# A change to a kernel

A Trainium2 kernel in raw Bass. Each change is traced through the code before it is run; then its result is given, and at the end why.

## The kernel

This version passes the check below. Parts that the changes do not touch are left out, as marked.

~~~python
import numpy as np
import concourse.bass as bass
from concourse import mybir
from contextlib import ExitStack
F32, BF16, I32, U32 = mybir.dt.float32, mybir.dt.bfloat16, mybir.dt.int32, mybir.dt.uint32
F32R = mybir.dt.float32r
ALU, ACT, AX = mybir.AluOpType, mybir.ActivationFunctionType, mybir.AxisListType
P = 128
L, D, H, DH = 1024, 256, 16, 16
DC = D // P
G = 4
HALF = 512
KC = L // P
UPB = H // G
STEPS = (L // HALF) * KC
SPB = UPB * STEPS
LEAD = STEPS + 10
NPART, NTERM = 2, 3
Q_RUNS, K_RUNS = ((0, 0, 1), (1, 0, 2)), ((0, 0, 2), (2, 0, 1))
ROWS = NTERM * DH
# ... lines 21 to 24 left out
NSTK = 3
NBR, NAR, NPR = 3, 2, 3
# ... lines 27 to 30 left out
NE, HID, NG, TOPK = 32, 128, 2, 2
RSQRT_SEED = 0x5F3759DF
def n_tiles(tokens):
    return (tokens * TOPK + NE * (P - 1)) // P
def const_layout(tiles):
    at, out = 0, {}
    for name, width in (("ident", P), ("tri", P), ("iota", max(tiles, P)),
                        ("scan", NG * NE * KC), ("pid", 1)):
        out[name] = (at, width)
        at += width
    return out, at
def schedule(nb):
    b_jobs, a_jobs = {}, {}
    put = lambda jobs, t, *job: jobs.setdefault(t, []).append(job)
    for b in range(nb):
# ... lines 46 to 52 stand in the diff
        for i in range(KC):
# ... lines 54 to 62 stand in the diff
QUARTER = L // QUARTERS
# ... lines 64 to 79 stand in the diff
    for t in range(first, steps_end):
        if 0 <= t < n_steps:
            for j in HEADS:
                b_no[("S", t, j)] = nb_all
                nb_all += 1
        for job in b_jobs.get(t, []):
            b_no[job] = nb_all
            nb_all += 1
        if 0 <= t + LEAD < n_steps:
            a_no[("A", t + LEAD)] = na_all
            na_all += 2
        for job in a_jobs.get(t, []):
            a_no[job] = na_all
            na_all += 1
    with ExitStack() as ctx:
        sb = lambda name, shape, dt=F32: ctx.enter_context(nc.sbuf_tensor(name + "_sb", shape, dt))
        ps = lambda name, shape: ctx.enter_context(nc.psum_tensor(name, shape, F32))
        sem = lambda name: ctx.enter_context(nc.semaphore(name))
        x_t = sb("x_t", [P, DC, L])
# ... lines 99 to 101 left out
        trig = sb("trig", [P, 2, L])
        router = sb("router", [P, DC, NG * NE])
        feat_qk = sb("feat_qk", [P, 2, L])
        feat = [feat_qk[:, i, :] for i in range(2)]
        swapped = sb("swapped", [P, L])
        parts = [sb(f"parts_{n}", [P, NPART, L]) for n in "qk"]
        x1_t = parts[0][:, :, :].rearrange("p n l -> p (n l)").rearrange("p (t c q) -> p t c q", c=DC, q=P)
        q_stack = [sb(f"q_stack{i}", [P, PAIRS_U, L]) for i in range(NSTK)]
        k_stack = [sb(f"k_stack{i}", [P, PAIRS_U, L]) for i in range(NSTK)]
# ... lines 111 to 116 left out
        o_feat = [sb(f"o_feat{i}", [P, DC, L]) for i in range(2)]
        o_den = sb("o_den", [P, DC, L])
        listed = keep["listed"]
        den = sb("den", [P, H * L // P])
# ... lines 121 to 123 left out
        logits = sb("logits", [P, KC * NG, NE])
# ... lines 125 to 129 left out
        hot = [sb(f"hot{i}", [P, NG, KC, NE], BF16) for i in range(TOPK)]
        totals, incl = (sb(n, [P, NG * NE * KC]) for n in ("totals", "incl"))
        rank_of = logits[:, :, :].rearrange("p a e -> p (a e)")
# ... lines 133 to 138 left out
        s_bfill, s_bdrain = sem("b_filled"), sem("b_drained")
        s_afill, s_adrain = sem("a_filled"), sem("a_drained")
        s_pv, s_ocp = sem("pv_done"), sem("o_copied")
        s_den = sem("den_moved")
        s_oraw = sem("o_raw_out")
        s_swap, s_parts = sem("swapped_in"), sem("parts_out")
        s_pool, s_mask = sem("pool_step"), sem("upper_parts_made")
        s_stack = [sem(f"stack_in{i}") for i in range(NSTK)]
        s_mrow = sem("max_rows_in")
        s_max, s_recip, s_norm = sem("max_parts_made"), sem("reciprocals_made"), sem("norm_step")
        s_scaled = sem("rows_scaled")
        s_top, s_route, s_rank = sem("top2_step"), sem("route_step"), sem("rank_step")
        s_x1 = sem("x1_out")
        s_eexp = sem("router_exp")
        s_blank, s_cleared = sem("blank_out"), sem("list_cleared")
        s_list = keep["s_list"]
        block = ctx.enter_context(nc.Block())
# ... lines 156 to 172 stand in the diff
            pool_no[(name, args)] = count
            count += {"split": SPLIT_STEPS, "bias_y": 1, "norm_o": 2 * DC, "choose": 0, "rank_sums": 0, "list": 0}[name]
        norm_o_done = lambda b: pool_no[("norm_o", (b,))] + 2 * DC
        split_done = lambda n: pool_no[("split", divmod(n, DC))] + SPLIT_STEPS
        def rotate(eng, b, c, which):
            at = pool_no[("split", (b, c))] + 3 * which
            n = b * DC + c
            f = feat[which]
            eng.wait_ge(s_bdrain, b_no[("QK"[which], b, c, QUARTERS - 1)] + 1)
            eng.wait_ge(s_swap, 16 * 2 * (2 * n + which + 1))
            eng.tensor_tensor(f[:, :], f[:, :], trig[:, 0, :], ALU.mult).then_inc(s_pool, 1)
            eng.tensor_tensor(swapped[:, :], swapped[:, :], trig[:, 1, :], ALU.mult).then_inc(s_pool, 1)
            eng.wait_ge(s_pool, at + 2)
            eng.tensor_tensor(f[:, :], f[:, :], swapped[:, :], ALU.add).then_inc(s_pool, 1)
        def lower(eng, b, c, which):
            n = b * DC + c
            eng.wait_ge(s_mask, 2 * n + which + 1)
            if n:
                eng.wait_ge(s_parts, 16 * 2 * n)
            eng.tensor_tensor(parts[which][:, 1, :], feat[which][:, :], parts[which][:, 0, :],
                              ALU.subtract).then_inc(s_pool, 1)
        def upper(vec, b, c, which):
# ... lines 195 to 201 stand in the diff
                              ALU.bitwise_and).then_inc(s_mask, 1)
        def norm_o(eng, b):
            at = pool_no[("norm_o", (b,))]
            eng.wait_ge(s_oraw, 16 * (G + 1) * UPB * (b + 1))
            eng.wait_ge(s_den, 16 * (2 + H) * (b + 1))
            for c in range(DC):
                o = o_feat[b % 2][:, c, :]
                eng.tensor_tensor(o, o, o_den[:, c, :], ALU.mult).then_inc(s_pool, 1)
                eng.wait_ge(s_pool, at + 2 * c + 1)
                eng.tensor_scalar(o, o, bias[:, 2, c:c + 1], None, ALU.add).then_inc(s_pool, 1)
        def choose(pool, b):
            n = KC * NG
# ... lines 214 to 217 left out
            pool.tensor_scalar(keep["weight"][:, 0, :, tile], by(denom[:, :]), 0.5, None, ALU.mult).then_inc(s_route, 1)
            for kk in range(TOPK):
                pool.tensor_copy(keep["expert"][:, kk, :, tile], by(top_idx[:, :, kk])).then_inc(s_route, 1)
            pool.wait_ge(s_route, at + 5)
            pool.tensor_tensor(keep["weight"][:, 1, :, tile], by(exps[:, n * NE:]),
                               keep["weight"][:, 0, :, tile], ALU.mult).then_inc(s_route, 1)
        def rank_sums(pool, b):
# ... lines 225 to 231 left out
            pool.tensor_tensor(get(totals[:, :]), get(totals[:, :]),
                              keep["count"][:, :, :].unsqueeze(3).to_broadcast([P, NG, NE, KC]), ALU.add).then_inc(s_rank, 1)
            pool.wait_ge(s_rank, at + 4)
            pool.tensor_tensor(keep["count"][:, :, :], keep["count"][:, :, :],
# ... lines 236 to 243 left out
        def _(sp):
            sp.dma_start(x_t[:, :, :], dram["x_t"][0]).then_inc(s_xt, 16)
            for dst, src in ((w_q, "w_q"), (bias, "bias"), (w_k, "w_k"), (consts, "consts"), (trig, "trig"), (w_v, "w_v"),
                             (w_o, "w_o"), (bo_row, "bo_row"), (router, "router")):
                sp.dma_start(dst[:], dram[src][:]).then_inc(s_par, 16)
            def swap(b, c, which):
                sp.wait_ge(s_bdrain, b_no[("QK"[which], b, c, QUARTERS - 1)] + 1)
# ... lines 251 to 256 left out
            def parts_out(b, c, which):
# ... lines 258 to 261 left out
            def stack(u):
# ... lines 263 to 265 left out
                if u >= NSTK:
                    sp.wait_ge(s_bfill, b_no[("S", STEPS * (u - NSTK + 1) - 1, HEADS[-1])] + 1)
                sp.wait_ge(s_ones, 2 * NSTK)
                for stk, which, runs in ((q_stack, 0, Q_RUNS), (k_stack, 1, K_RUNS)):
                    src = dram["parts"][b * DC + c, which].rearrange("t (r j) l -> (t r) j l", j=2 * G)
                    for side in range(2):
                        head = (g % 2) * G + side
                        for term, part, n in runs:
                            lo = side * SIDE + term * DH
                            sp.dma_start(stk[u % NSTK][lo:lo + n * DH, :, :],
                                         src[part * DH:(part + n) * DH, head:head + G - 1:2, :]
                                         ).then_inc(s_stack[u % NSTK], 16)
            def max_row(u):
                sp.wait_ge(s_bdrain, b_no[("M", u)] + 1)
# ... lines 280 to 286 left out
            def o_out(u):
                b, g = divmod(u, UPB)
                sp.wait_ge(s_ocp, 2 * (u + 1))
                if g == 0 and b >= 2:
                    sp.wait_ge(s_afill, a_no[("O", b - 2, KC - 1)] + 1)
# ... lines 292 to 303 left out
            def den_out(b):
# ... lines 305 to 309 left out
                for h in range(H):
                    lo = h % (P // DH) * DH
                    sp.dma_start(o_den[lo:lo + DH, h * DH // P, :],
                                 dram["inv"][b, h:h + 1, :].to_broadcast([DH, L])).then_inc(s_den, 16)
            def blank(i):
                tiles = dram["rows"].rearrange("(t p) w -> p t w", p=P)[:, i * BLANK:min((i + 1) * BLANK, n_tiles(nb * L)), :]
                if i == 0:
                    sp.wait_ge(s_ones, 2 * NSTK + 4)
                    sp.dma_start(dram["list"].rearrange("(p a w) o -> p a (w o)", p=P, w=D),
                                 keep["blank"][:, 0:D].bitcast(I32).unsqueeze(1).to_broadcast([P, NE * nb * L // (P * D), D])
                                 ).then_inc(s_cleared, 16)
                sp.dma_start(tiles, keep["blank"][:, :].unsqueeze(1).to_broadcast([P, tiles.shape[1], D + 2])
                             ).then_inc(s_blank, 16)
            def next_x(b):
                sp.wait_ge(s_bfill, max(b_no[("K", b - 1, 1, QUARTERS - 1)], b_no[("V", b - 1, KC - 1)]) + 1)
                sp.dma_start(x_t[:, :, :], dram["x_t"][b]).then_inc(s_xt, 16)
            def residual(b):
                if b:
                    sp.wait_ge(s_x1, 16 * b)
                    sp.wait_ge(s_bfill, b_no[("T", b - 1, KC // 2 - 1)] + 1)
                sp.dma_start(y[:, :, :], dram["x"][b]).then_inc(s_y, 16)
            def x1_out(b):
                sp.wait_ge(s_scaled, KC * (b + 1))
                sp.dma_start(dram["x1"][b * L:(b + 1) * L, :].rearrange("(t p) d -> p t d", p=P),
                             y[:, :, :]).then_inc(s_x1, 16)
            turns = []
            for i in range(n_blank):
                turns.append(((i + 1) * (n_steps - 8) / (n_blank + 1) + 0.5, 9, blank, (i,)))
            for b in range(nb):
                for c in range(DC):
# ... lines 340 to 354 stand in the diff
                turns.append((STEPS * u - 6, 2, max_row, (u,)))
                turns.append((STEPS * (u + 1) + 2, 3, o_out, (u,)))
            turns.sort(key=lambda x: (x[0], x[1]))
            for _, _, transfer, args in turns:
                transfer(*args)
            sp.wait_ge(s_x1, 16 * nb)
            sp.wait_ge(s_blank, 16 * n_blank)
            sp.wait_ge(s_cleared, 16)
        @block.gpsimd
        def _(pool):
            for i in range(NSTK):
                for n, lo in enumerate((SIDE // 2, SIDE + SIDE // 2)):
# ... lines 367 to 374 left out
            pool.memset(keep["blank"][:, :], 0.0).then_inc(s_ones, 1)
            pool.wait_ge(s_ones, 2 * NSTK + 4)
            pool.wait_ge(s_par, 16 * 9)
            for _, name, args in pool_order:
# ... lines 379 to 385 left out
                elif name == "bias_y":
                    b, = args
                    pool.wait_ge(s_y, 16 * (b + 1))
                    pool.tensor_tensor(y[:, :, :], y[:, :, :], bo_row[:, :].unsqueeze(1).to_broadcast([P, KC, D]),
                                       ALU.add).then_inc(s_pool, 1)
                elif name == "norm_o" and args != (nb - 1,):
                    norm_o(pool, *args)
                elif name == "choose":
                    choose(pool, *args)
                elif name == "rank_sums":
                    rank_sums(pool, *args)
                elif name == "list":
# ... lines 398 to 404 stand in the diff
            def arrived():
                filled[0] += 1
                act.wait_ge(s_bfill, filled[0])
                return ps_b[(filled[0] - 1) % NBR]
            def features(which, b, c, q):
                src = arrived()
                if (b, c) == (0, 0):
                    act.wait_ge(s_par, 16 * 9)
                elif q == 0:
                    act.wait_ge(s_pool, split_done(b * DC + c - 1))
                act.activation(feat[which][:, q * QUARTER:(q + 1) * QUARTER], src[:, 0:QUARTER], ACT.Identity,
                               bias=bias[:, which, c:c + 1]).then_inc(s_bdrain, 1)
            def values(b, i):
                src = arrived()
                if b >= 2:
                    act.wait_ge(s_pv, SPB * (b - 1))
                act.activation(v_sb[b % 2][:, i * H * VW:(i + 1) * H * VW].rearrange("p (h d) -> p h d", d=VW)[:, :, 0:DH],
                               src[:, 0:D].rearrange("p (h d) -> p h d", d=DH), ACT.Copy).then_inc(s_bdrain, 1)
            def columns(b, i):
# ... lines 424 to 430 stand in the diff
                src = arrived()
                if u:
                    act.wait_ge(s_mrow, 16 * 2 * NPART * u)
                act.activation(max_rows[:, :], src[0:G * KC * NPART, 0:P], ACT.Copy).then_inc(s_bdrain, 1)
            for t in range(first, steps_end):
                if 0 <= t < n_steps:
                    for j in HEADS:
                        src = arrived()
                        if t >= NPR:
                            act.wait_ge(s_pv, t - NPR + 1)
                        act.activation(probs[t % NPR][:, j, :], src[:, :], ACT.Exp,
                                       scale=float(DH) ** -0.5).then_inc(s_bdrain, 1)
                n = t - PV_LAG
                if 0 <= n < n_steps and n % KC == KC - 1:
                    done = n // KC
                    act.wait_ge(s_pv, n + 1)
                    if done >= 2 and done % 2 == 0:
                        act.wait_ge(s_oraw, 16 * (G + 1) * (done // 2))
                    act.activation(o_raw[:, done % 2, :], ps_o[:, :], ACT.Copy).then_inc(s_ocp, 1)
                for name, *args in b_jobs.get(t, []):
                    if name in ("Q", "K"):
                        features("QK".index(name), *args)
                    elif name == "V":
                        values(*args)
                    elif name == "T":
                        columns(*args)
# ... lines 457 to 469 stand in the diff
        def _(pe):
            b_next, a_next = [0], [0]
            def b_tile():
                n = b_next[0]
                b_next[0] += 1
                if n >= NBR:
                    pe.wait_ge(s_bdrain, n - NBR + 1)
                return ps_b[n % NBR]
            def a_tile():
                n = a_next[0]
                a_next[0] += 1
                if n >= NAR:
                    pe.wait_ge(s_adrain, n - NAR + 1)
                return ps_a[n % NAR]
            def features(which, b, c, q):
# ... lines 485 to 489 left out
                for dc in range(DC):
                    ins = pe.matmul(out[:, 0:QUARTER], w[:, dc, c * P:(c + 1) * P], x_t[:, dc, q * QUARTER:(q + 1) * QUARTER],
                                    start=dc == 0, stop=dc == DC - 1)
                ins.then_inc(s_bfill, 1)
            def values(b, i):
                out = b_tile()
                for dc in range(DC):
                    ins = pe.matmul(out[:, 0:D], x_t[:, dc, i * P:(i + 1) * P], w_v[:, dc, :],
                                    start=dc == 0, stop=dc == DC - 1)
                ins.then_inc(s_bfill, 1)
            def columns(b, i):
                out = b_tile()
                pe.wait_ge(s_scaled, KC * (b + 1))
                for a in range(2):
                    for dc in range(DC):
                        at = (a * DC + dc) * P
                        ins = pe.transpose(out[:, at:at + P], y[:, 2 * i + a, dc * P:(dc + 1) * P], con("ident"))
                ins.then_inc(s_bfill, 1)
            def maxima_rows(u):
                out = b_tile()
                pe.wait_ge(s_max, MAX_STEPS * (u + 1))
                pe.transpose(out[0:G * KC * NPART, 0:P], max_parts[:, :, :, :].rearrange("p s i n -> p (s i n)"),
                             con("ident")).then_inc(s_bfill, 1)
            def project_out(b, i):
                out = a_tile()
                pe.wait_ge(s_pool, norm_o_done(b))
                for c in range(DC):
# ... lines 517 to 528 stand in the diff
                out = a_tile()
                pe.wait_ge(s_route, ROUTE_STEPS * (b + 1))
                for half, lhs in enumerate((ones_bf, tri_bf)):
                    for kk in range(TOPK):
                        ins = pe.matmul(out[:, half, :], lhs[:, :], hot[kk][:, :, :, :].rearrange("p g t e -> p (g t e)"),
                                        start=kk == 0, stop=kk == TOPK - 1)
                ins.then_inc(s_afill, 1)
            def score_t(t, j):
                u, s = divmod(t, STEPS)
                qh, kc = divmod(s, KC)
                lo, jj = j % 2 * SIDE, j // 2
                out = b_tile()
# ... lines 541 to 545 left out
            def score(ta, side, kh, out):
                u, i = divmod(ta, STEPS)
# ... lines 548 to 551 left out
                ins = pe.matmul(out[:, kh, :], q_stack[u % NSTK][lo:lo + ROWS, jj, qt * P:(qt + 1) * P].bitcast(F32R),
                                k_stack[u % NSTK][lo:lo + ROWS, jj, kh * HALF:(kh + 1) * HALF].bitcast(F32R),
                                start=True, stop=True)
                if kh == 1:
                    ins.then_inc(s_afill, 1)
            def pv(t):
                u, s = divmod(t, STEPS)
                b, g = divmod(u, UPB)
                kc = s % KC
                pe.wait_ge(s_bdrain, b_no[("S", t, HEADS[-1])] + 1)
                if t % SPB == 0:
                    pe.wait_ge(s_bdrain, b_no[("V", b, KC - 1)] + 1)
# ... lines 564 to 566 left out
                for j in range(G):
                    at = (kc * H + g * G + j) * VW
                    ins = pe.matmul(ps_o[32 * j:32 * j + 32, :], v[:, at:at + 32], probs[t % NPR][:, j, :],
                                    start=kc == 0, stop=kc == KC - 1)
                ins.then_inc(s_pv, 1)
            pe.wait_ge(s_ones, 2 * NSTK + 3)
            pe.wait_ge(s_set, 2)
            for t in range(first, steps_end):
                ta = t + LEAD
                in_a, in_b = 0 <= ta < n_steps, 0 <= t < n_steps
                for k in range(2):
# ... lines 578 to 583 left out
                    if k == 0 and 0 <= t - PV_LAG < n_steps:
                        pv(t - PV_LAG)
                for name, *args in b_jobs.get(t, []):
# ... lines 587 to 590 left out
                    elif name == "T":
# ... lines 592 to 594 left out
                for name, *args in a_jobs.get(t, []):
                    if name == "O":
                        project_out(*args)
                    elif name == "L":
                        route(*args)
                    else:
                        count(*args)
        @block.vector
        def _(vec):
            filled = [0]
            def arrived():
                filled[0] += 1
                vec.wait_ge(s_afill, filled[0])
                return ps_a[(filled[0] - 1) % NAR]
            def add_heads(b, i):
# ... lines 610 to 618 stand in the diff
                                src[:, 0, :].rearrange("p (g t e) -> p g t e", g=NG, t=KC)).then_inc(s_rank, 1)
                vec.tensor_copy(rank_of[:, :], src[:, 1, :]).then_inc(s_adrain, 1)
            def split_max(u):
                vec.wait_ge(s_adrain, a_no[("A", STEPS * (u + 1) - 1)] + 2)
                if u:
                    vec.wait_ge(s_bfill, b_no[("M", u - 1)] + 1)
                vec.tensor_scalar(max_parts[:, :, 0, :].bitcast(I32), maxima[u % 2][:, :, :].bitcast(I32), TOP12, None,
                                  ALU.bitwise_and).then_inc(s_max, 1)
                vec.wait_ge(s_max, MAX_STEPS * u + 1)
                vec.tensor_tensor(max_parts[:, :, 1, :], maxima[u % 2][:, :, :], max_parts[:, :, 0, :],
                                  ALU.subtract).then_inc(s_max, 1)
                yield 2
            def split_upper(b, c, which):
                upper(vec, b, c, which)
                yield 0
            def recip(b):
                vec.wait_ge(s_den, 16 * ((2 + H) * b + 1))
                vec.reciprocal(den[:, :], den[:, :]).then_inc(s_recip, 1)
                yield 6
            def norm(b):
                at = NORM_STEPS * b
                vec.wait_ge(s_adrain, a_no[("O", b, KC - 1)] + 1)
                for i in range(KC):
                    vec.bn_stats(stats[:, i, :], y[:, i, :]).then_inc(s_norm, 1)
                    yield 3
                vec.wait_ge(s_norm, at + KC)
                for i in range(KC):
                    vec.bn_aggr(mean_var[:, i, :], stats[:, i, :]).then_inc(s_norm, 1)
                    yield 1
                vec.wait_ge(s_norm, at + 2 * KC)
                yield from inverse_root(vec, s_norm, at + 2 * KC, mean_var[:, :, 1], rstd, half_var, newton)
                vec.wait_ge(s_norm, at + 2 * KC + 12)
                vec.scalar_tensor_tensor(shift[:, :], mean_var[:, :, 0], -1.0, rstd[:, :], ALU.mult, ALU.mult).then_inc(s_norm, 1)
                yield 1
# ... lines 653 to 659 stand in the diff
                vec.wait_ge(s_top, at + n)
                vec.tensor_tensor(shifted[:, 0:n * NE].rearrange("p (a e) -> p a e", e=NE), logits[:, :, :],
                                  top_val[:, :, 0:1].to_broadcast([P, n, NE]), ALU.subtract).then_inc(s_top, 1)
                yield 6
                vec.tensor_tensor(shifted[:, n * NE:], top_val[:, :, 1], top_val[:, :, 0], ALU.subtract).then_inc(s_top, 1)
                yield 1
                for i in range(n):
                    vec.max_index(top_idx[:, i, :], top_val[:, i, :], logits[:, i, :]).then_inc(s_top, 1)
                    yield 1
            def route(b):
                n = KC * NG
                at = ROUTE_STEPS * b
                vec.wait_ge(s_eexp, b + 1)
                vec.tensor_reduce(denom[:, :], exps[:, 0:n * NE].rearrange("p (a e) -> p a e", e=NE), AX.X, ALU.add).then_inc(s_route, 1)
                yield 6
                vec.wait_ge(s_route, at + 1)
                vec.reciprocal(denom[:, :], denom[:, :]).then_inc(s_route, 1)
                yield 1
            def marks(b):
                tile = slice(b * KC, (b + 1) * KC)
                vec.wait_ge(s_route, ROUTE_STEPS * b + 6)
                for kk in range(TOPK):
                    vec.tensor_tensor(hot[kk][:, :, :, :],
                                      con("iota")[:, 0:NE].unsqueeze(1).unsqueeze(1).to_broadcast([P, NG, KC, NE]),
                                      keep["expert"][:, kk, :, tile].unsqueeze(3).to_broadcast([P, NG, KC, NE]),
                                      ALU.is_equal).then_inc(s_route, 1)
                    yield 6
            def ranks(b):
                at = RANK_STEPS * b
                vec.wait_ge(s_rank, at + 1)
                vec.wait_ge(s_adrain, a_no[("R", b)] + 1)
                vec.tensor_tensor_scan(incl[:, :], con("scan"), totals[:, :], 0.0, ALU.mult, ALU.add).then_inc(s_rank, 1)
                yield 6
            def ranks_of_choices(b):
                at = RANK_STEPS * b
                tile = slice(b * KC, (b + 1) * KC)
                rr = rank_of[:, :].rearrange("p (g t e) -> p g t e", g=NG, t=KC)
                ii = incl[:, :].rearrange("p (g t e) -> p g t e", g=NG, t=KC)
                vec.wait_ge(s_rank, at + 8)
                vec.tensor_reduce(keep["rank"][:, 0, :, tile], ii, AX.X, ALU.add).then_inc(s_rank, 1)
                yield 6
                vec.tensor_reduce(keep["rank"][:, 1, :, tile], rr, AX.X, ALU.add).then_inc(s_rank, 1)
                yield 6
                vec.wait_ge(s_rank, at + 10)
                if b:
                    vec.wait_ge(s_list, 16 * TOPK * KC * b)
                vec.scalar_tensor_tensor(listed[:, :, :], keep["expert"][:, :, 0, tile], float(nb * L),
                                         keep["rank"][:, :, 0, tile], ALU.mult, ALU.add).then_inc(s_rank, 1)
                yield 1
            chores = [(STEPS * u - 10, 0, split_max(u)) for u in range(n_units)]
# ... lines 710 to 719 stand in the diff
                    ready = [x for x in chores if x[0] <= t and (room > 0 or x[1] == 0)]
                    if not ready:
                        break
                    chore = min(ready, key=lambda x: (x[1] != 0, x[0]))
                    cost = next(chore[2], None)
                    if cost is None:
                        chores.remove(chore)
                    else:
                        room -= cost
            vec.wait_ge(s_par, 16 * 9)
            vec.memset(keep["count"][:, :, :], 0.0).then_inc(s_set, 1)
            vec.tensor_scalar(keep["token"][:, :], con("iota")[:, 0:nb * KC], float(P), con("pid"), ALU.mult,
# ... lines 732 to 739 left out
            for t in range(first, steps_end):
                if t == n_steps + 7:
# ... lines 742 to 744 left out
                if 0 <= ta < n_steps:
                    u, i = divmod(ta, STEPS)
                    if i == 0 and u >= 2:
                        vec.wait_ge(s_max, MAX_STEPS * (u - 1))
                    for k in range(2):
                        src = arrived()
                        vec.tensor_reduce(maxima[u % 2][:, 1 - k, i:i + 1], src[:, :, :].rearrange("p a q -> p (a q)"), AX.X,
                                          ALU.max).then_inc(s_adrain, 1)
                between(t)
                for name, *args in a_jobs.get(t, []):
                    if name == "O":
                        add_heads(*args)
                    elif name == "L":
                        take_logits(*args)
                    else:
                        take_counts(*args)
            for _, _, chore in sorted(chores, key=lambda x: x[0]):
# ... lines 762 to 782 left out
def tables(tiles):
    cols, width = const_layout(tiles)
    out = np.zeros((P, width), np.float32)
    trig = np.zeros((P, 2, L), np.float32)
    put = lambda name, v: out.__setitem__((slice(None), slice(cols[name][0], cols[name][0] + cols[name][1])), v)
    inv_freq = (np.float32(1.0) / np.float32(10000.0) ** (np.arange(0, DH, 2, dtype=np.float32) / np.float32(DH))).astype(np.float32)
    angle = (np.arange(L, dtype=np.float32)[:, None] * inv_freq[None, :]).astype(np.float32).T
# ... lines 790 to 792 left out
    put("ident", np.eye(P, dtype=np.float32))
    put("tri", np.triu(np.ones((P, P), np.float32), 1))
    put("iota", np.arange(cols["iota"][1], dtype=np.float32)[None, :])
    put("scan", (np.arange(NG * NE * KC) % KC != 0).astype(np.float32)[None, :])
    put("pid", np.arange(P, dtype=np.float32)[:, None])
    return out, trig
def host_arrays(inp, nb):
# ... lines 800 to 802 left out
    out = {
        "x_t": np.ascontiguousarray(x.transpose(0, 2, 1).reshape(nb, DC, P, L).transpose(0, 2, 1, 3)),
        "x": np.ascontiguousarray(x.reshape(nb, KC, P, D).transpose(0, 2, 1, 3)),
        "w_q": chunks(inp["attn_Wq"].T[:, by_dim]),
        "w_k": chunks(inp["attn_Wk"].T[:, by_dim]),
        "w_v": chunks(inp["attn_Wv"].T),
        "w_o": chunks(inp["attn_Wo"].T),
        "bias": np.ascontiguousarray(np.stack([inp["attn_bq"][by_dim], inp["attn_bk"][by_dim], inp["attn_bv"]])
                                     .reshape(3, DC, P).transpose(2, 0, 1)),
        "bo_row": np.ascontiguousarray(np.broadcast_to(inp["attn_bo"][None, :], (P, D))),
        "router": chunks(np.concatenate([inp["ffn_router_w0"], inp["ffn_router_w1"]], axis=1)),
    }
    out["consts"], out["trig"] = tables(n_tiles(nb * L))
    by_chunk = lambda w: w.reshape(NE, DC, P, HID).transpose(2, 0, 1, 3)
    for g in range(NG):
        out[f"w_gu{g}"] = np.ascontiguousarray(np.stack([by_chunk(inp[f"ffn_wg{g}"]), by_chunk(inp[f"ffn_wu{g}"])], axis=3))
        out[f"w_d{g}"] = np.ascontiguousarray(inp[f"ffn_wd{g}"].transpose(1, 0, 2))
    return out
def expert_phase(nc, nb, dram, keep, cols):
    tokens = nb * L
# ... lines 823 to 825 left out
    NXG, NXT, NY, NXS, NID = 6, 3, 4, 4, 11
    NC = TOPK * NXS
    ACC_STEP = 10
    CHORE = 4
    PAIRS = TOPK * TT
# ... lines 831 to 840 left out
    with ExitStack() as ctx:
        sb = lambda name, shape, dt=F32: ctx.enter_context(nc.sbuf_tensor(name + "_sb", shape, dt))
        ps = lambda name, shape: ctx.enter_context(nc.psum_tensor(name, shape, F32))
        sem = lambda name: ctx.enter_context(nc.semaphore(name))
        consts = keep["consts"]
# ... lines 846 to 850 left out
        spread = [sb(f"spread{i}", [P, TOPK, D + 2]) for i in range(NXS)]
        meta = sb("meta", [P, TT, TOPK, 2])
# ... lines 853 to 859 left out
        back = [spread[i // TOPK][:, i % TOPK, 0:D] for i in range(NC)]
        NB = min(TT, NE * DC * 2 * HID // (TOPK * D))
        last = w_gu[1][:, 0:NB * TOPK * D].rearrange("p (n k d) -> p n k d", n=NB, k=TOPK)
# ... lines 863 to 871 left out
        pos_f = sb("pos_f", [P, TOPK, TT])
        pos = sb("pos", [P, TOPK, NG, TT], I32)
# ... lines 874 to 904 left out
        s_scales, s_fin, s_out = sem("scales_ready"), sem("normalised"), keep["s_out"]
# ... lines 906 to 921 left out
        def spread_out(eng, t):
            if t >= 0:
                eng.wait_ge(s_list[t % NXS], 16 * TOPK * (t // NXS + 1))
        def load_ids(sp, n):
            if n == 0:
                sp.wait_ge(s_owner, 1)
                sp.wait_ge(keep["s_list"], 16 * TOPK * KC * nb)
# ... lines 929 to 932 left out
            sp.dma_start(ids[:, n:n + 1], dram["list"][bass.ds(at, P), :]).then_inc(s_ids[n % NID], 16)
        def load_spread(sp, t):
            spread_out(sp, t - NXS)
            sp.dma_start(spread[t % NXS][:, :, 0:D],
                         dram["x1"][t * P:(t + 1) * P, :].unsqueeze(1).to_broadcast([P, TOPK, D])).then_inc(s_xs[t % NXS], 16)
# ... lines 938 to 945 left out
        def load_last(sp, t):
            if t >= NB:
                sp.wait_ge(s_add, PAIRS + t - NB + 1)
            lo = NT * P + t * P * TOPK
            sp.dma_start(last[:, t % NB, :, :],
                         dram["y"][1][lo:lo + P * TOPK, :].rearrange("(p k) d -> p k d", k=TOPK)).then_inc(s_last[t % NB], 16)
# ... lines 952 to 959 left out
        adds = [(0, t, kk) for t in range(TT) for kk in range(TOPK)]
        @block.sync
        def _(sp):
# ... lines 963 to 969 left out
            for n in range(N):
# ... lines 971 to 988 left out
                for b in range(nb):
                    if n == NT + 2 + ACC_STEP * b:
                        if b == 0:
                            sp.wait_ge(s_gu, NT)
                        sp.dma_start(acc[:, b * KC:(b + 1) * KC, :],
                                     dram["x1"][b * L:(b + 1) * L, :].rearrange("(t p) d -> p t d", p=P)).then_inc(s_acc[b], 16)
# ... lines 995 to 998 left out
        def _(pool):
# ... lines 1000 to 1005 left out
            def spread_rows(t):
                pool.wait_ge(s_xs[t % NXS], 16 * (t // NXS + 1))
                pool.wait_ge(s_meta, t + 1)
                for kk in range(TOPK):
                    pool.indirect_dma_start(dram["rows"], bass.IndirectOffsetOnAxis(ap=pos[:, kk, 1, t:t + 1], axis=0),
                                            spread[t % NXS][:, kk, :], None).then_inc(s_list[t % NXS], 16)
# ... lines 1012 to 1015 left out
            def fetch(a):
                g, t, kk = adds[a]
# ... lines 1018 to 1023 left out
                pool.indirect_dma_start(back[a % NC], None, dram["y"][g],
                                        bass.IndirectOffsetOnAxis(ap=pos[:, kk, g, t:t + 1], axis=0)).then_inc(s_back[a % NC], 16)
            list_tokens(pool, nb - 1, dram, keep)
# ... lines 1027 to 1066 left out
        def _(pe):
# ... lines 1068 to 1070 left out
            def transpose_x(n):
# ... lines 1072 to 1077 left out
                for dc in range(DC):
                    ins = pe.transpose(ps_x[n % 2][:, dc, :], x_rows[n % NXG][:, dc * P:(dc + 1) * P], con("ident"))
                ins.then_inc(s_xt, 1)
            def gate_up(n, e):
# ... lines 1082 to 1087 left out
                for dc in range(DC):
                    ins = pe.matmul(ps_g[n % 2][:, 0:2 * HID], x_cols[n % NXT][:, dc, :],
                                    w_gu[g][:, bass.ds(e * (DC * 2 * HID) + dc * 2 * HID, 2 * HID)],
                                    start=dc == 0, stop=dc == DC - 1)
                ins.then_inc(s_gu, 1)
# ... lines 1093 to 1125 left out
        def _(vec):
            done = [0]
            def step(ins, chained=True):
                ins.then_inc(s_route, 1)
# ... lines 1130 to 1132 left out
            def positions(g):
                n = TT // POS_CUTS
                for kk in range(TOPK):
                    for i in range(POS_CUTS):
                        tiles = slice(i * n, (i + 1) * n)
                        step(vec.tensor_tensor(full[:, :, :], con("iota")[:, 0:NE].unsqueeze(1).to_broadcast([P, n, NE]),
                                               keep["expert"][:, kk, g, tiles].unsqueeze(2).to_broadcast([P, n, NE]), ALU.is_equal))
# ... lines 1140 to 1143 left out
                        step(vec.tensor_reduce(pos_f[:, kk, tiles], full[:, :, :], AX.X, ALU.add))
                        yield
                step(vec.tensor_tensor(pos_f[:, :, :], pos_f[:, :, :], keep["rank"][:, :, g, :], ALU.add))
# ... lines 1147 to 1149 left out
            def metas():
                place_t = meta[:, :, :, 0]
                step(vec.tensor_scalar(tile_id[:, 0:1], con("pid"), float(TOPK), float(NT * P), ALU.mult, ALU.add))
                for kk in range(TOPK):
                    step(vec.tensor_scalar(place_t[:, :, kk], con("iota")[:, 0:TT], float(TOPK * P), tile_id[:, 0:1],
                                           ALU.mult, ALU.add), chained=kk == TOPK - 1)
                step(vec.tensor_scalar(place_t[:, :, 1], place_t[:, :, 1], 1.0, None, ALU.add))
                step(vec.tensor_copy(meta[:, :, :, 1], keep["weight"][:, :, 1, :].rearrange("p k t -> p t k")))
# ... lines 1158 to 1162 left out
            step(vec.tensor_scalar(n_int[:, :, :], keep["count"][:, :, :], float(P - 1), None, ALU.add))
            step(vec.tensor_scalar(n_int[:, :, :], n_int[:, :, :], 7, None, ALU.arith_shift_right))
            step(vec.tensor_copy(n_fl[:, :, :], n_int[:, :, :]))
            for g in range(NG):
                ins = vec.tensor_tensor_scan(ends[:, g, :], ones_ne[:, g, :], n_fl[:, g, :], 0.0, ALU.mult, ALU.add)
                step(ins, chained=g == NG - 1)
# ... lines 1169 to 1191 left out
            chores = positions(0)
# ... lines 1193 to 1216 left out
            def add(a):
                g, t, kk = adds[a]
# ... lines 1219 to 1222 left out
                vec.scalar_tensor_tensor(acc[:, t, :], back[a % NC], keep["weight"][:, kk, g, t:t + 1], acc[:, t, :],
                                         ALU.mult, ALU.add).then_inc(s_add, 1)
            for n in range(N + 2):
                tile_work(n)
                if CHORE <= n < NT:
                    next(chores, None)
# ... lines 1229 to 1268 left out
def build(nc, nb, a):
    tokens = nb * L
    cols, width = const_layout(n_tiles(tokens))
    with ExitStack() as ctx:
        sb = lambda name, shape, dt=F32: ctx.enter_context(nc.sbuf_tensor(name + "_sb", shape, dt))
        keep = {
            "rank": sb("rank", [P, TOPK, NG, nb * KC]),
            "expert": sb("expert", [P, TOPK, NG, nb * KC]),
            "weight": sb("weight", [P, TOPK, NG, nb * KC]),
# ... lines 1278 to 1281 left out
            "listed": sb("listed", [P, TOPK, KC], I32),
# ... lines 1283 to 1285 left out
        dram = dict(a)
        dram["parts"] = nc.dram_tensor("parts_dram", [nb * DC, 2, NPART, P, L], F32, kind="Internal").ap()
        dram["den"] = nc.dram_tensor("den_dram", [nb, H, L], F32, kind="Internal").ap()
        dram["inv"] = nc.dram_tensor("inv_dram", [nb, H, L], F32, kind="Internal").ap()
        listed = n_tiles(tokens) * P
        dram["list"] = nc.dram_tensor("list_dram", [NE * tokens, 1], I32, kind="Internal").ap()
        dram["rows"] = nc.dram_tensor("rows_dram", [listed, D + 2], F32, kind="Internal").ap()
        dram["y"] = [nc.dram_tensor(f"y_dram{g}", [listed + g * tokens * TOPK, D], F32, kind="Internal").ap()
                     for g in range(NG)]
        dram["x1"] = nc.dram_tensor("x1_dram", [tokens, D], F32, kind="Internal").ap()
        attention_phase(nc, nb, dram, keep, cols)
        expert_phase(nc, nb, dram, keep, cols)
def kernel(**inputs):
# ... lines 1299 to 1305 left out
    args["out"] = nc.dram_tensor("out", (nb, L, D), F32, kind="ExternalOutput").ap()
    build(nc, nb, args)
    return run_bass_kernel_spmd(nc, [arrays], core_ids=[0]).results[0]["out"]
~~~

## The check

Each version is built for the chip and then run in the instruction-level simulator with its race detector on. The run must end, and the outputs must be finite and agree with the reference within bounds. A version can fail by a data race, a semaphore race, a deadlock, NaN or inf, wrong values, a read of memory that it has not written, or a refusal by the build. The simulator fills memory that was never written with NaN and refuses most reads of bytes that still belong to an earlier tile. The race detector takes semaphore waits and drains, with what follows from them, as order. Queue order serves between TensorE's matmuls and transposes, except in the row-tile case below; on another engine it does not order a compute instruction's write after an earlier compute instruction's read, whatever the distance. It also counts as data races, when nothing orders them, two engines on one PSUM bank and 32-partition quadrant, reads included; two matmuls from different row tiles of one tiling mode into one bank and quadrant; and two Pool instructions in which different Q7 cores both read or both write the same 16 partitions, the cores being counted from each operand's start partition. A wait on an engine's compute instruction covers its earlier compute instructions. Most reads of SBUF or PSUM bytes last written under another tensor's name are refused, padding included.

## Change 1, to the kernel above

~~~diff
--- before.py
+++ after.py
@@ -46,7 +46,7 @@
         start, end = SPB * b, SPB * (b + 1)
         for u in range(UPB):
             put(b_jobs, start + STEPS * u - 7, "M", UPB * b + u)
-        for c, at in enumerate((start - 50, start - 20)):
+        for c, at in enumerate((start - 56, start - 24)):
             for q in range(QUARTERS):
                 put(b_jobs, at + q, "Q", b, c, q)
                 put(b_jobs, at + QUARTERS + q, "K", b, c, q)
@@ -54,9 +54,9 @@
             put(b_jobs, start - 7 + i, "V", b, i)
             put(a_jobs, end + 22 + i, "O", b, i)
         for i in range(KC // 2):
-            put(b_jobs, end + 46 + i, "T", b, i)
-        put(a_jobs, end + 51, "L", b)
-        put(a_jobs, end + 72, "R", b)
+            put(b_jobs, end + 48 + i, "T", b, i)
+            put(a_jobs, end + 50 + i, "L", b, i)
+        put(a_jobs, end + 76, "R", b)
     return b_jobs, a_jobs
 BLANK = 4
 QUARTERS = 4
@@ -64,16 +64,17 @@
 HEADS = (0, 2, 1, 3)
 MAX_STEPS, NORM_STEPS, TOP_STEPS, ROUTE_STEPS, RANK_STEPS = 2, 2 * KC + 13, 2 * KC * NG + 2, 8, 11
 SPLIT_STEPS = 8
-def list_tokens(pool, b, dram, keep):
+def list_tokens(pool, b, dram, keep, pace=lambda n: None):
     for t in range(KC):
         for kk in range(TOPK):
+            pace(t * TOPK + kk)
             pool.indirect_dma_start(dram["list"], bass.IndirectOffsetOnAxis(ap=keep["listed"][:, kk, t:t + 1], axis=0),
                                     keep["token"][:, b * KC + t:b * KC + t + 1], None).then_inc(keep["s_list"], 16)
 def attention_phase(nc, nb, dram, keep, cols):
     b_jobs, a_jobs = schedule(nb)
     n_steps = SPB * nb
     first = min(b_jobs)
-    steps_end = n_steps + 82
+    steps_end = n_steps + 86
     n_units = UPB * nb
     n_blank = -(-n_tiles(nb * L) // BLANK)
     b_no, a_no, nb_all, na_all = {}, {}, 0, 0
@@ -156,17 +157,17 @@
         consts = keep["consts"]
         con = lambda name: consts[:, cols[name][0]:cols[name][0] + cols[name][1]]
         pool_no = {}
-        k_step = lambda b, c: SPB * b + (-42, -12)[c]
+        k_step = lambda b, c: SPB * b + (-48, -16)[c]
         pool_order = []
         for b in range(nb):
             for c in range(DC):
                 pool_order.append((k_step(b, c), "split", (b, c)))
-            pool_order.append((SPB * b + 54, "bias_y", (b,)))
+            pool_order.append((SPB * b + 57, "bias_y", (b,)))
             pool_order.append((SPB * (b + 1) + 8, "norm_o", (b,)))
-            pool_order.append((SPB * (b + 1) + 66, "choose", (b,)))
-            pool_order.append((SPB * (b + 1) + 74, "rank_sums", (b,)))
+            pool_order.append((SPB * (b + 1) + 69, "choose", (b,)))
+            pool_order.append((SPB * (b + 1) + 78, "rank_sums", (b,)))
             if b < nb - 1:
-                pool_order.append((SPB * (b + 2) + 32, "list", (b,)))
+                pool_order.append((SPB * (b + 2) + 27, "list", (b,)))
         pool_order.sort(key=lambda x: x[0])
         count = 0
         for _, name, args in pool_order:
@@ -195,7 +196,7 @@
             n = b * DC + c
             vec.wait_ge(s_pool, pool_no[("split", (b, c))] + 3 * (which + 1))
             if which == 0 and c == 1 and b >= 2:
-                vec.wait_ge(s_afill, a_no[("L", b - 2)] + 1)
+                vec.wait_ge(s_afill, a_no[("L", b - 2, KC // 2 - 1)] + 1)
             if n:
                 vec.wait_ge(s_parts, 16 * 2 * n)
             vec.tensor_scalar(parts[which][:, 0, :].bitcast(I32), feat[which][:, :].bitcast(I32), TOP12, None,
@@ -340,15 +341,15 @@
                     t = k_step(b, c)
                     turns.append((t + 1, 0, swap, (b, c, 0)))
                     turns.append((t + 3, 0, swap, (b, c, 1)))
-                    turns.append((t + 9, 0, parts_out, (b, c, 0)))
-                    turns.append((t + 10, 0, parts_out, (b, c, 1)))
+                    turns.append((t + 13, 0, parts_out, (b, c, 0)))
+                    turns.append((t + 14, 0, parts_out, (b, c, 1)))
                     for g in (2 * c, 2 * c + 1):
                         u = UPB * b + g
-                        turns.append((max(t + 11, STEPS * (u - 2) + 1), 1, stack, (u,)))
-                turns.append((SPB * b + 52, 4, residual, (b,)))
+                        turns.append((max(t + 15, STEPS * (u - 2) + 1), 1, stack, (u,)))
+                turns.append((SPB * b + 54, 4, residual, (b,)))
                 turns.append((SPB * (b + 1) + 3, 4, den_in, (b,)))
                 turns.append((SPB * (b + 1) + 6, 4, den_out, (b,)))
-                turns.append((SPB * (b + 1) + 47, 5, x1_out, (b,)))
+                turns.append((SPB * (b + 1) + 48, 5, x1_out, (b,)))
                 if b + 1 < nb:
                     turns.append((SPB * b + 3, 6, next_x, (b + 1,)))
             for u in range(n_units):
@@ -398,7 +399,9 @@
                     b, = args
                     pool.wait_ge(s_rank, RANK_STEPS * (b + 1))
                     pool.wait_ge(s_cleared, 16)
-                    list_tokens(pool, b, dram, keep)
+                    after = SPB * (b + 2) + 28
+                    list_tokens(pool, b, dram, keep,
+                                lambda n: pool.wait_ge(s_pv, min(after + 2 * n, n_steps)))
         @block.scalar
         def _(act):
             filled = [0]
@@ -424,7 +427,7 @@
                 src = arrived()
                 act.wait_ge(s_parts, 16 * 2 * min((b + 2) * DC + 1, nb * DC))
                 if i == 0 and b == nb - 1:
-                    act.wait_ge(s_afill, a_no[("L", b - 1)] + 1)
+                    act.wait_ge(s_afill, a_no[("L", b - 1, KC // 2 - 1)] + 1)
                 act.activation(x1_t[:, 2 * i:2 * i + 2, :, :], src[:, :].rearrange("p (a b c) -> p a b c", a=2, b=DC),
                                ACT.Copy).then_inc(s_bdrain, 1)
             def maxima_rows(u):
@@ -457,13 +460,13 @@
                     else:
                         maxima_rows(*args)
                 for b in range(nb):
-                    i = t - SPB * (b + 1) - 42
+                    i = t - SPB * (b + 1) - 43
                     if 0 <= i < KC // 2:
                         act.wait_ge(s_norm, NORM_STEPS * (b + 1))
                         for a in (2 * i, 2 * i + 1):
                             act.activation(y[:, a, :], y[:, a, :], ACT.Identity, bias=shift[:, a:a + 1],
                                            scale=rstd[:, a:a + 1]).then_inc(s_scaled, 1)
-                    if t == SPB * (b + 1) + 63:
+                    if t == SPB * (b + 1) + 67:
                         act.wait_ge(s_top, TOP_STEPS * (b + 1))
                         act.activation(exps[:, :], shifted[:, :], ACT.Exp).then_inc(s_eexp, 1)
         @block.tensor
@@ -517,12 +520,12 @@
                     ins = pe.matmul(out[:, 0, 0:D], o_feat[b % 2][:, c, i * P:(i + 1) * P], w_o[:, c, :],
                                     start=c == 0, stop=c == DC - 1)
                 ins.then_inc(s_afill, 1)
-            def route(b):
+            def route(b, i):
                 out = a_tile()
-                pe.wait_ge(s_bdrain, b_no[("T", b, KC // 2 - 1)] + 1)
-                for i in range(KC):
+                pe.wait_ge(s_bdrain, b_no[("T", b, i)] + 1)
+                for a in range(2):
                     for dc in range(DC):
-                        ins = pe.matmul(out[:, 0, i * NG * NE:(i + 1) * NG * NE], x1_t[:, i, dc, :], router[:, dc, :],
+                        ins = pe.matmul(out[:, 0, a * NG * NE:(a + 1) * NG * NE], x1_t[:, 2 * i + a, dc, :], router[:, dc, :],
                                         start=dc == 0, stop=dc == DC - 1)
                 ins.then_inc(s_afill, 1)
             def count(b):
@@ -610,9 +613,11 @@
                 src = arrived()
                 vec.wait_ge(s_pool, pool_no[("bias_y", (b,))] + 1)
                 vec.tensor_tensor(y[:, i, :], src[:, 0, 0:D], y[:, i, :], ALU.add).then_inc(s_adrain, 1)
-            def take_logits(b):
+            def take_logits(b, i):
                 src = arrived()
-                vec.tensor_copy(logits[:, :, :], src[:, 0, :].rearrange("p (a e) -> p a e", e=NE)).then_inc(s_adrain, 1)
+                n = 2 * NG * NE
+                vec.tensor_copy(logits[:, 2 * NG * i:2 * NG * (i + 1), :],
+                                src[:, 0, 0:n].rearrange("p (a e) -> p a e", e=NE)).then_inc(s_adrain, 1)
             def take_counts(b):
                 src = arrived()
                 vec.tensor_copy(totals[:, :].rearrange("p (g e t) -> p g t e", g=NG, t=KC),
@@ -653,7 +658,7 @@
             def top2(b):
                 n = KC * NG
                 at = TOP_STEPS * b
-                vec.wait_ge(s_adrain, a_no[("L", b)] + 1)
+                vec.wait_ge(s_adrain, a_no[("L", b, KC // 2 - 1)] + 1)
                 for i in range(n):
                     vec.max(top_val[:, i, :], logits[:, i, :]).then_inc(s_top, 1)
                     yield 1
@@ -710,10 +715,10 @@
             for b in range(nb):
                 for c in range(DC):
                     if b or c:
-                        chores += [(k_step(b, c) + 5, 0, split_upper(b, c, 0)), (k_step(b, c) + 8, 0, split_upper(b, c, 1))]
+                        chores += [(k_step(b, c) + 8, 0, split_upper(b, c, 0)), (k_step(b, c) + 11, 0, split_upper(b, c, 1))]
                 end = SPB * (b + 1)
-                chores += [(end + 5, 1, recip(b)), (end + 30, 2, norm(b)), (end + 52, 3, top2(b)), (end + 64, 4, route(b)),
-                           (end + 69, 4, marks(b)), (end + 73, 5, ranks(b)), (end + 80, 6, ranks_of_choices(b))]
+                chores += [(end + 5, 1, recip(b)), (end + 30, 2, norm(b)), (end + 55, 3, top2(b)), (end + 68, 4, route(b)),
+                           (end + 72, 4, marks(b)), (end + 77, 5, ranks(b)), (end + 84, 6, ranks_of_choices(b))]
             def between(t):
                 room = 4 if 0 <= t + LEAD < n_steps else 1 << 30
                 while True:
~~~

### Trace

1. Hunks in order.
 - `schedule`: Q/K jobs move to start-56 and start-24, T to end+48+i. L becomes four jobs at end+50+i, and R moves to end+76.
 - `list_tokens` gains `pace`, called before each of 16 indirect DMAs; `steps_end` is +86.
 - `k_step` becomes (-48, -16). The Pool times of bias_y, choose, rank_sums and list move.
 - `upper` and ACT `columns` wait on the last L job (`s_afill`).
 - SP turns for parts_out, stack, residual and x1_out shift.
 - Pool "list" now waits `s_pv >= min(after + 2n, n_steps)`.
 - ACT scaling moves to end+43 and exp to end+67.
 - PE `route(b, i)` writes 128 columns of one `ps_a` tile; `take_logits(b, i)` copies 4 rows of `logits`.
 - Vector chores shift, split_upper to k_step+8 and k_step+11 among them.

2. Constants: STEPS = 2*8 = 16, UPB = 4, SPB = 64, LEAD = 26, NAR = 2, NBR = 3. `first` = -56.

3. L numbering. `a_no` gives each ("L", b, i) one number. PE fills one tile per job and vector drains one, so the counts agree. At end+50..53 each step has one L after its two A tiles, in the same order on both engines.

4. L data. For i = 0, x1_t tiles 0 and 1 go to columns 0..127; for i = 3, tiles 6 and 7 do. `take_logits` copies n = 128 columns into rows 4i..4i+3, so 16 rows = KC*NG are covered. `top2` waits for the last drain. Every 64-column group has start on dc 0 and stop on dc 1, one group after another, so cleared bits do not harm an open group. The wait on T(b, i) covers exactly tiles 2i and 2i+1.

5. Does T(b) overwrite `parts[0]` too early? T runs at end+48. It waits `s_parts` for (b+2)*DC+1 splits, the last of which is split(b+2, 0), with k_step end+16 and parts_out at end+29/30. Split(b+2, 1) writes `parts[0]` only after the last L fill (`a_no[("L", b - 2, KC // 2 - 1)] + 1`). That closes both directions.

6. Norm pacing. Norm starts at end+30; bn_stats takes 4 steps, bn_aggr 2, and the root and shift a few more. ACT now waits for it at end+43, one step later than before. PE needs `s_scaled` at end+48 and ACT delivers it at end+46. Top2 from end+55 costs 16+6+1+16 at 4 per step and ends near end+64, before the exp at end+67. No cycle appears here.

7. `logits` is also `rank_of`. Does take_logits(b+1) race with ranks_of_choices(b)? The latter falls at end+84 = 20 steps into the next tail; norm(b+1), from step 30 of that tail, waits on `s_norm`, and such a wait covers the vector engine's earlier instructions. Ordered.

8. Pool order around the paced list. Let S = SPB*(b+2). Entries: choose(b) S+5, norm_o(b+1) S+8, rank_sums(b) S+14, split(b+3, 0) S+64-48 = S+16, list(b) S+27, split(b+3, 1) S+64-16 = S+48, bias_y(b+2) S+57. So split(b+3, 1) stands behind list(b) in Pool's in-order stream.

9. Pacing values: `after = SPB * (b + 2) + 28`. n = 0 waits s_pv >= S+28, n = 8 waits S+44, n = 15 waits S+58. `ins.then_inc(s_pv, 1)` is once per `pv(t)`, so S+58 means pv(S+57) has finished. Pool cannot start split(b+3, 1) before that.

10. Who needs split(b+3, 1)? Vector chore `(k_step(b, c) + 8, 0, split_upper(b, c, 0))` is due at S+48+8 = S+56. It has priority 0, so `between(S+56)` runs it whatever the room. `upper` begins with `vec.wait_ge(s_pool, pool_no[("split", (b, c))] + 3 * (which + 1))`, the first rotate of that split. The vector engine stops at step S+56 until Pool leaves the list.

11. How far does PE get meanwhile? Vector has drained both A tiles of step S+56 before `between`. PE at step S+57 fills the two `ps_a` tiles. At step S+58, k = 0, `a_tile` needs `s_adrain >= n - NAR + 1`, the drain of step S+57's first tile, which vector has not issued. `in_a` holds, since S+58+26 = S+84 < n_steps when batch b+3 exists. There are no a_jobs at S+56 to S+58.

12. Last pv issued: `if k == 0 and 0 <= t - PV_LAG < n_steps: pv(t - PV_LAG)` follows the scoring of k = 0. PE stuck in k = 0 of S+58 has issued at most pv(S+57-PV_LAG), so s_pv is at most S+58-PV_LAG. The definition of PV_LAG is left out. `pv(t)` waits for the drain of S(t, HEADS[-1]) and is placed inside k = 0, before the second pass of the step, so a lag of at least 1 fits the printed structure. Then s_pv tops out at S+57 or less, below S+58.

13. The cycle: Pool's 16th list DMA waits for pv(S+57); PE waits for a vector drain; vector waits for Pool's rotate. Nothing else increments these semaphores. Does the old order show it? The old list had no pv waits, so Pool passed on to the split. The cap `n_steps` helps only the list for b = nb-2, where S = n_steps and no split follows.

14. Does the case occur? It needs b+3 < nb, so nb >= 4: with nb = 4, list(0) waits up to 186, split(3, 1) is at 176 and its upper part at vector step 184. PE stalls at step 186 with pv at most 185-PV_LAG. The value of nb is not printed; the batch-lag code (`b >= 2` waits, `(b + 2) * DC + 1`) suits at least four batches.

15. SP: the parts_out of split(b+3, 1) at S+61 waits behind the same cycle and offers no way out. Residual at end+54 waits T's PE fill at end+51, which is harmless.

16. Weighing: the split L path, the aliases and the shifted times hold. The paced list closes a three-engine wait cycle that is certain on any schedule if nb >= 4 and PV_LAG >= 1. The forecast is a deadlock; the remaining doubt is the unseen nb and PV_LAG.

Verdict before the run: it deadlocks (chance of passing: 10 in 100).

### Result

The version deadlocked.

~~~text
DeadlockException: Deadlock detected!
simulate(): machine quiescent with 13 timeline(s) still parked — deadlock:
  Core 0: DVE waits for PL, PL waits for PE, PE waits for DVE.
  Core 0: DVE is stuck at I-21879 (EventSemaphore, just before kernel.py:202): pool_step (Sem117) is 66 and must be >= 69. PL I-1511 (TensorTensor, kernel.py:184) would add 1, but comes 3 instructions after I-1507, where PL is stuck; 101 more instructions would add to it.
  Core 0: PL is stuck at I-1507 (RegisterMove, just before kernel.py:71): pv_done (Sem111) is 184 and must be >= 186. PE I-13606 (Matmult, kernel.py:572) would add 1, but comes 8 instructions after I-13595, where PE is stuck; 327 more instructions would add to it.
  Core 0: PE is stuck at I-13595 (Matmult, kernel.py:555): a_drained (Sem110) is 447 and must be >= 448. DVE I-21886 (TensorReduce, kernel.py:756) would add 1, but comes 6 instructions after I-21879, where DVE is stuck; 680 more instructions would add to it.
  Core 0: SP is stuck at I-518 (DMACopy, kernel.py:257): pool_step (Sem117) is 66 and must be >= 69. PL I-1511 (TensorTensor, kernel.py:184) would add 1, but comes 3 instructions after I-1507, where PL is stuck; 101 more instruct
~~~

## Trying a fix

Step 13 found it: DVE needs pool_step 69 (has 66), PL needs pv_done 186 = 156 + 2*15 (has 184), PE needs a_drained 448 (has 447). The paced list must end before split(b+3, 1) is due; one step per DMA supplies that.

~~~diff
--- before.py
+++ after.py
@@ -402,5 +402,5 @@
                     after = SPB * (b + 2) + 28
                     list_tokens(pool, b, dram, keep,
-                                lambda n: pool.wait_ge(s_pv, min(after + 2 * n, n_steps)))
+                                lambda n: pool.wait_ge(s_pv, min(after + n, n_steps)))
         @block.scalar
         def _(act):
~~~

With S = SPB * (b + 2), the last wait falls from S+58 to S+43, below the S+56 that PE reaches while DVE waits. For list(0) it is 171, before split(3, 1) at 176. The list stays paced and the cap still serves list(nb - 2). No buffer or semaphore count changes. The remaining risk is a fault in the later tail that the deadlock hid, such as a race around the divided logits. Chance of passing: 87 in 100.

The patched version passed the check.

The run confirms that the wait cycle is gone and shows no further fault; the patched version was not run on a chip. The patch cures the fault and keeps the pacing, giving up half the spacing: the waits span 15 steps, not 30. "must end before split(b+3, 1) is due" is too strict: a last wait of S+56 is still met with DVE stopped. S+56 is the count in `s_pv`; PE itself reaches step S+58.

## Why change 1 failed

The deciding rule comes from the code: in-order streams whose waits form a cycle cannot go on. Before the change the list had no `s_pv` waits, so Pool left it without waiting for any `pv` and passed on to the split. The Trainium skill's page on debugging hangs lists unsatisfiable semaphore waits as a cause, so a chip would hang too (not run).

The trace in hindsight. Steps 8 to 13 decided it, with step 9's S+58 against step 12's ceiling of S+58-PV_LAG as the core. The doubts left open in steps 12 and 14 are settled: `s_pv` at 184 equals S+58-PV_LAG with S = 128, so the lag is 2, and a stuck split of batch 3 shows at least four batches. Step 12 inferred the lag from the position of `pv`, its definition being left out. Step 13's "Nothing else increments these semaphores" rests partly on left-out lines for `s_pool`, since the last `norm_o` is issued outside the printed Pool branch; the message names only Pool as the next to add. Step 15 has SP waiting in parts_out at S+61, but the message's line 257 falls in the left-out part of `swap`, so SP stops earlier, likely at the second swap of that split, due at S+51. In the last two batches the L jobs and top2 come after the last A tile, so step 3's two A tiles per step and step 6's top2 pace of 4 per step do not hold there; the deadlock does not turn on either.

To carry over. When waits on another engine's progress are added to pace work on an in-order queue, compute the largest value waited for and check that it can still be reached when every engine in that progress chain has stopped where it needs a later item on the queue.
